# A change to a kernel

A Trainium2 kernel in raw Bass. Each change is traced through the code before it is run; then its result is given, and at the end why.

## The inputs

From the reference program:

~~~python
kernel_name = 'mk_seq_preln_d1_jaxref_r8_412ad1'
_drawn_inputs = setup_inputs
def setup_inputs(seed: int=0):
    np.random.seed(seed)
    _w = jnp.asarray
    def _L0_attn_setup():
        import jax, jax.numpy as jnp
        import numpy as np
        HIDDEN = 256
        N_HEADS = 16
        HEAD_DIM = HIDDEN // N_HEADS
        def rotate_half(x):
            x1, x2 = jnp.split(x, 2, axis=-1)
            return jnp.concatenate([-x2, x1], axis=-1)
        key = jax.random.key(seed)
        k0, k1, k2, k3, k4 = jax.random.split(key, 5)
        B, S = (1, 256)
        scale = 1.0 / np.sqrt(HIDDEN)
        return {'hidden_states': jax.random.normal(k0, (B, S, HIDDEN), dtype=jnp.float32), 'Wq': jax.random.normal(k1, (HIDDEN, HIDDEN), dtype=jnp.float32) * scale, 'Wk': jax.random.normal(k2, (HIDDEN, HIDDEN), dtype=jnp.float32) * scale, 'Wv': jax.random.normal(k3, (HIDDEN, HIDDEN), dtype=jnp.float32) * scale, 'Wo': jax.random.normal(k4, (HIDDEN, HIDDEN), dtype=jnp.float32) * scale, 'gate': jnp.zeros((1, N_HEADS, 1, 1), dtype=jnp.float32)}
    _L0_attn_in = _L0_attn_setup()
    def _L0_ffn_setup():
        import jax, jax.numpy as jnp
        import numpy as np
        B, S, H, F, E, K = (2, 128, 256, 688, 8, 2)
        key = jax.random.key(seed)
        k0, k1, k2, k3, k4 = jax.random.split(key, 5)
        x = jax.random.normal(k0, (B, S, H), dtype=jnp.float32)
        router_w = jax.random.normal(k1, (E, H), dtype=jnp.float32) * 0.02
        gate_w = jax.random.normal(k2, (E, F, H), dtype=jnp.float32) * 0.02
        up_w = jax.random.normal(k3, (E, F, H), dtype=jnp.float32) * 0.02
        down_w = jax.random.normal(k4, (E, H, F), dtype=jnp.float32) * 0.02
        return {'x': x, 'router_w': router_w, 'gate_w': gate_w, 'up_w': up_w, 'down_w': down_w}
    _L0_ffn_in = _L0_ffn_setup()
    _d = {'L0_attn_hidden_states': _L0_attn_in['hidden_states'], 'L0_attn_Wq': _L0_attn_in['Wq'], 'L0_attn_Wk': _L0_attn_in['Wk'], 'L0_attn_Wv': _L0_attn_in['Wv'], 'L0_attn_Wo': _L0_attn_in['Wo'], 'L0_attn_gate': _L0_attn_in['gate'], 'L0_ffn_router_w': _L0_ffn_in['router_w'], 'L0_ffn_gate_w': _L0_ffn_in['gate_w'], 'L0_ffn_up_w': _L0_ffn_in['up_w'], 'L0_ffn_down_w': _L0_ffn_in['down_w']}
    _x0 = _d['L0_attn_hidden_states']
    _d['L0_attn_hidden_states'] = jax.random.normal(jax.random.fold_in(jax.random.key(seed), 1), (1, 1024, 256), dtype=_x0.dtype)
    del _x0
    return _d
def setup_inputs(seed=0):
    import zlib
    import numpy as np
    out = dict(_drawn_inputs(seed))
    spreads = {'L0_attn_gate': (0.0, 0.8)}
    factors = {'L0_ffn_router_w': 3.276,
     'L0_ffn_gate_w': 2.879,
     'L0_ffn_up_w': 2.855,
     'L0_ffn_down_w': 2.86}
    for name, (base, spread) in spreads.items():
        noise = np.random.default_rng([zlib.crc32(name.encode()), seed]).standard_normal(out[name].shape)
        drawn = base * np.exp(spread * noise) if base else spread * noise
        out[name] = jnp.asarray(drawn.astype(out[name].dtype))
    for name, factor in factors.items():
        out[name] = (out[name] * factor).astype(out[name].dtype)
    return out
~~~

## The kernel

This version passes the check below. Parts that the changes do not touch are left out, as marked.

~~~python
from contextlib import ExitStack
import concourse.bass as bass
from concourse import mybir
from concourse.alu_op_type import AluOpType as ALU
import numpy as np
ACT = mybir.ActivationFunctionType
F32, BF16, U32, I32 = mybir.dt.float32, mybir.dt.bfloat16, mybir.dt.uint32, mybir.dt.int32
AX = mybir.AxisListType
P = 128
T, H, NH = 1024, 256, 16
HD = H // NH
TT, HB = T // P, H // P
HALF = T // 2
E, F, K = 8, 688, 2
FB = [P, P, P, P, 88, 88]
# ... lines 16 to 22 stand in the diff
NQ = NH // 4
UNITS = 2 * NQ
STEPS = 32
GROUPS = 6
QPART = [0, 0, 1, 1, 0, 2]
KPART = [0, 1, 0, 1, 2, 0]
# ... lines 29 to 31 left out
C_ID, C_MASK, C_TRI, C_LTI, C_J, C_IOTA = 0, 128, 256, 384, 448, 512
C_EVEN = C_IOTA + E
C_ROW0 = C_EVEN + PAIRS
C_PAD = C_ROW0 + NTILE + 1
C_TOK = C_PAD + 1
C_LIST = C_TOK + TT
C_TAU = C_LIST + E
NCONST = C_TAU + (NTILE + 1) * E
def constants():
    c = np.zeros((P, NCONST), np.float32)
    p = np.arange(P)
    c[:, C_ID:C_ID + P] = np.eye(P)
    c[:, C_MASK:C_MASK + P] = p[:, None] // HD == p[None] // HD
    c[:, C_TRI:C_TRI + P] = p[:, None] < p[None]
    e = np.arange(E)
# ... lines 47 to 54 stand in the diff
    c[:, C_TAU:] = np.repeat(np.arange(NTILE + 1), E)
    inv_freq = np.float32(1) / np.float32(10000) ** (np.arange(0, H, 2, dtype=np.float32) / np.float32(H))
    angle = inv_freq[:, None] * np.arange(T, dtype=np.float32)[None]
    return c, np.stack([np.cos(angle), np.sin(angle)], 1).astype(np.float32)
def block_kernel(nc, x_d, w_d, rope_d, const_d, gate_d, router_d, gu_d, dn_d, out_d):
    ctx = ExitStack()
    with ctx:
        WORDS = 53200
        mem = ctx.enter_context(nc.sbuf_tensor("mem", [P, WORDS], F32))
        psum = ctx.enter_context(nc.psum_tensor("psum", [P, 8, 512], F32))
        def words(at, *shape, dt=F32, parts=P):
            n = int(np.prod(shape))
# ... lines 67 to 76 left out
        xn = words(G, TT, H)
        kfeat_tok = words(G, TT, H)
        xnT = words(G + 2048, HB, T)
        qfeat = words(G + 2048, HB, T)
        rope = words(G + 4096, 2, T)
        relu = words(G + 4096, HB, T)
        wqkv = words(G + 6144, 3, HB, H)
        kT = words(G + 7680, HB, T)
        qT = words(G + 9728, HB, T)
        parts = words(G + 11776, 2, 3, HB, T, dt=BF16)
        tmp = words(G + 17920, 4, HALF)
        kfeat = words(G + 19968, HB, T)
# ... lines 89 to 93 left out
        dn = words(A, len(FB), E, H)
        kst = words(A, NQ, 4, T, dt=BF16)
# ... lines 96 to 99 left out
        def keep(*shape, dt=F32, parts=P):
            n = int(np.prod(shape))
            n = n if dt != BF16 else (n + 1) // 2
            v = words(at[0], *shape, dt=dt, parts=parts)
            at[0] += n
            return v
        x = keep(TT, H)
        b_v = at[0]
        v = keep(TT, HB, P + 8)
        vst = keep(2, TT, 4, 32)
        lin = keep(TT, H)
        b_end = at[0]
        comb = keep(4, H)
        wo = keep(HB, H)
        const = keep(NCONST)
        xn2 = keep(4, K, ROW)
        ident_b = keep(P, dt=BF16)
        state = keep(HB, P + 8)
        stat = keep(TT, 6)
        mv = keep(TT, 2)
        rstd = keep(TT)
# ... lines 121 to 124 left out
        half_c = keep(TT)
# ... lines 126 to 136 left out
        topi = keep(4, 8, dt=U32)
        topf = keep(4, K)
        onehot = keep(K, 4, E)
        chosen = keep(TT, E, dt=BF16)
        tri_b = keep(P, dt=BF16)
        ones_b = keep(P, dt=BF16)
# ... lines 143 to 145 left out
        cnt = keep(E)
        cmp = keep(E, E)
        tiles = keep(E)
        cum = keep(E)
        base = keep(E)
        pos = keep(4, E)
        sel = keep(K, 4, E)
        slot_f = keep(K, 4)
        slot = keep(2, K, 4, dt=U32)
        tau = keep(NTILE + 1, E)
        tau_n = keep(NTILE + 1, E)
# ... lines 157 to 164 stand in the diff
        pairs_i = keep(2, dt=I32)
        meta = keep(2, 2, dt=U32)
# ... lines 167 to 177 stand in the diff
        parts_d = nc.dram_tensor("parts_d", [2, 3, H, T], BF16).ap()
        xg_d = nc.dram_tensor("xg_d", [NSLOT, ROW], F32).ap()
        sum_d = nc.dram_tensor("sum_d", [T + P, H], F32).ap()
        def sem(name):
            return ctx.enter_context(nc.semaphore(name))
        x_in = [sem(f"x_in{i}") for i in range(4)]
        w_in = [sem(f"w_in{i}") for i in range(3)]
        rope_in, ident_in, const_in, gate_in, wo_in, router_in = (sem(n) for n in
            ("rope_in", "ident_in", "const_in", "gate_in", "wo_in", "router_in"))
        ones_set, kst_set, xg_set, xg_filled = (sem(n) for n in ("ones_set", "kst_set", "xg_set", "xg_filled"))
        identb_ready = sem("identb_ready")
        dve_step = sem("dve_step")
        var_ready, rstd_ready, xn_ready, xnT_ps, xnT_ready = (sem(n) for n in
            ("var_ready", "rstd_ready", "xn_ready", "xnT_ps", "xnT_ready"))
        qk_ps, rope_mul, rope_ready = sem("qk_ps"), sem("rope_mul"), sem("rope_ready")
        hi_ready, res_ready, mid_ready, lo_ready = (sem(n) for n in ("hi_ready", "res_ready", "mid_ready", "lo_ready"))
        part_out = [[sem(f"part_out{i}_{s}") for s in range(3)] for i in range(4)]
        v_ps, v_ready = sem("v_ps"), sem("v_ready")
        neg_ready, relu_ready, nexp_ready, feat_ready = (sem(n) for n in
            ("neg_ready", "relu_ready", "nexp_ready", "feat_ready"))
        kft_ps, kft_ready, st_ps, st_ready, lin_ps, lin_ready = (sem(n) for n in
            ("kft_ps", "kft_ready", "st_ps", "st_ready", "lin_ps", "lin_ready"))
        gexp_ready, gate_ready = sem("gexp_ready"), sem("gate_ready")
        k_in, q_in = sem("k_in"), sem("q_in")
        k0_in = sem("k0_in")
        sc_ps, max_ready, mhl_ready, mT_ps, mT_ready, mrow_in = (sem(n) for n in
            ("sc_ps", "max_ready", "mhl_ready", "mT_ps", "mT_ready", "mrow_in"))
        sct_ps, exp_ready, av_ps, osb_ready, v_staged = (sem(n) for n in
            ("sct_ps", "exp_ready", "av_ps", "osb_ready", "v_staged"))
# ... lines 207 to 215 stand in the diff
            ("xgT_ps", "xgT_ready", "gu_ps", "silu_ready", "hid_ready"))
        hidT_ps, hidT_ready, y_ps, y_ready, y_taken, y_added = (sem(n) for n in
            ("hidT_ps", "hidT_ready", "y_ps", "y_ready", "y_taken", "y_added"))
        out_done = sem("out_done")
        QK_IDX = [(0, 0), (0, 1), (1, 0), (1, 1)]
        x_v = x_d.rearrange("o (n p) h -> p (o n) h", p=P)
# ... lines 222 to 225 left out
        ALL = STEPS * UNITS
# ... lines 227 to 235 left out
        LIN = [list(range(g, min(g + 3, HB * TT))) for g in range(0, HB * TT, 3)]
# ... lines 237 to 239 left out
        LAST = STEPS * (UNITS - 1)
        def score_bank(n, t):
            return n % 4 if isinstance(n, int) and n >= LAST else 4 + t % 2
        POST = {NQ * STEPS + n: w for n, w in {
            13: (0, "combT", 0), 14: (0, "copy", 0), 15: (0, "combT", 1), 16: (0, "copy", 1),
            18: (0, "wo", 0), 19: (0, "add", 0), 27: (0, "wo", 1), 28: (0, "add", 1), 31: (0, "norm", 0),
# ... lines 246 to 254 left out
        def _(sp):
            for i in range(4):
                sp.dma_start(x[:, 2 * i:2 * i + 2, :], x_v[:, 2 * i:2 * i + 2, :]).then_inc(x_in[i], 16)
                if i == 0:
                    sp.dma_start(ident, const_d[:, 0:P]).then_inc(ident_in, 16)
            sp.dma_start(const[:, P:], const_d[:, P:]).then_inc(const_in, 16)
            sp.dma_start(wqkv[:, 1], w_d[:, 1]).then_inc(w_in[1], 16)
            sp.dma_start(wo, w_d[:, 3]).then_inc(wo_in, 16)
            sp.dma_start(router, router_d).then_inc(router_in, 16)
            def parts_out(i):
                w, hf = QK_IDX[i]
                for s, ready in enumerate((hi_ready, mid_ready, lo_ready)):
                    sp.wait_ge(ready, i + 1)
                    sp.dma_start(pv[w, s][:, :, cols(hf)], parts[:, w, s, :, cols(hf)]).then_inc(part_out[i][s], 16)
            def k_stack(qd, done):
                for g in range(GROUPS):
                    src = parts_d[0, KPART[g]].rearrange("(q j r) t -> q r j t", j=4, r=HD)[qd]
                    sp.dma_start(kst[g * HD:(g + 1) * HD, qd], src).then_inc(done, 16)
            def q_stack(qd, hf, sl, groups=range(GROUPS)):
                for g in groups:
                    src = parts_d[1, QPART[g]].rearrange("(q j r) t -> q r j t", j=4, r=HD)[qd]
                    sp.dma_start(qst[g * HD:(g + 1) * HD, sl], src[:, :, cols(hf)]).then_inc(q_in, 16)
            def max_rows(u, sl):
                sp.wait_ge(mT_ready, u + 1)
                for s in range(2):
                    dst = qst[SROWS + s:SROWS + s + 1, sl].rearrange("p j q -> p (j q)")
                    sp.dma_start(dst, mT[16 * s:16 * s + 16]).then_inc(mrow_in, 16)
            parts_out(0)
            parts_out(1)
            for i in range(2):
                for s in range(3):
                    sp.wait_ge(part_out[i][s], 16)
            k_stack(0, k0_in)
            parts_out(2)
            for s in range(3):
                sp.wait_ge(part_out[2][s], 16)
                q_stack(0, 0, 0, [g for g in range(GROUPS) if QPART[g] == s])
            for qd in range(1, NQ):
                k_stack(qd, k_in)
                sp.wait_ge(k_in, 16 * GROUPS * qd)
                sp.wait_ge(q_in, 16 * GROUPS * qd)
                q_stack(qd, 0, qd)
            parts_out(3)
            for s in range(3):
                sp.wait_ge(part_out[3][s], 16)
            max_rows(0, 0)
            max_rows(1, 1)
            with sp.Fori(1, NQ + 1) as u:
                sp.wait_ge(exp_ready, STEPS * u)
                sp.wait_ge(q_in, 16 * GROUPS * (u + 3))
                q_stack(u - 1, 1, (u + 3) % 4)
# ... lines 306 to 323 stand in the diff
                with sp.If_lt(sp.to_reg(i), pairs):
                    for r in (1, 2):
                        t = 2 * i + r
                        sp.wait_ge(xgT_ready, t)
                        load_xg(t + 1, (r + 1) % 2)
            sp.wait_ge(y_added, 32 * pairs + 16 * left + 16)
            sp.dma_start(out_d.rearrange("o (p n) h -> p (o n h)", p=P),
                         sum_d[0:T].rearrange("(p n) h -> p (n h)", p=P)).then_inc(out_done, 16)
            sp.wait_ge(out_done, 16)
        @block.gpsimd
        def _(pool):
# ... lines 335 to 343 left out
            two = float(np.array(0xBF80BF80, np.uint32).view(np.float32))
            pool.wait_ge(rstd_ready, 4)
            pool.memset(mem[SROWS:SROWS + 2, A:A + 2 * NQ * T], two).then_inc(kst_set, 1)
            pool.wait_ge(kst_set, 1)
            for i, (w, hf) in enumerate(QK_IDX):
                o, c = (kT, qT)[w], cols(hf)
                pool.wait_ge(rope_mul, i + 1)
                nc.gpsimd.tensor_tensor(o[:, 0, c], tmp[:, 0], tmp[:, 1], ALU.subtract)
                nc.gpsimd.tensor_tensor(o[:, 1, c], tmp[:, 2], tmp[:, 3], ALU.add).then_inc(rope_ready, 1)
            tv = tmp.rearrange("p (b h) c -> p b (h c)", b=HB)
            for i, dst in enumerate((kfeat, qfeat)):
# ... lines 355 to 358 left out
                nc.gpsimd.tensor_tensor(dst, relu, tv, ALU.add).then_inc(feat_ready, 1)
            def stage_v(u, sl, qd):
                c = qd % 2 * 4 * HD
                src = v[:, :, qd // 2, c:c + 4 * HD].rearrange("p n (j c) -> p n j c", c=HD)
                nc.gpsimd.tensor_copy(vst[:, sl, :, :, 0:HD], src).then_inc(v_staged, 1)
# ... lines 364 to 371 left out
            def fill(lo, hi):
                pool.dma_start(xg_d[lo:hi].rearrange("(n p) h -> p n h", p=P),
                               xn2[:, 0, 0:1].to_broadcast([P, (hi - lo) // P, ROW])).then_inc(xg_filled, 16)
            for e in range(E):
                for m in range(2):
                    pool.wait_ge(av_ps, 4 * (e - e % 2) + 2 * (e % 2) + m + 1)
                    if m == 0:
                        fill(e * T, (e + 1) * T)
                    elif e < E - 1:
                        pool.dma_start(gu[:, e], gu_d[:, e]).then_inc(gu_in, 16)
                    else:
                        fill(E * T, NSLOT)
                if e in (2, 4, 6):
                    u = e // 2 + 1
                    stage_v(u, u % 2, u % NQ)
            pool.wait_ge(av_ps, 8 * NQ)
            stage_v(NQ + 1, (NQ + 1) % 2, 1)
            def scatter(hf):
                pool.wait_ge(slot_ready, hf + 1)
                for n in range(4):
# ... lines 392 to 398 stand in the diff
                stage_v(u, u % 2, u % NQ)
            pool.wait_ge(xg_filled, 16 * (E + 1))
            scatter(0)
            pool.wait_ge(sct_ps, ALL)
            for c, (o, n) in enumerate(zip(FO, FB)):
                pool.dma_start(dn[0:n, c], dn_d[o:o + n]).then_inc(dn_in, 16)
            reciprocal_root(slice(4, 8), 6)
            pool.wait_ge(lg_ps, 2)
            pool.dma_start(gu[:, E - 1], gu_d[:, E - 1]).then_inc(gu_in, 16)
            scatter(1)
            pool.wait_ge(sum_init, 48)
            def add_y(t, par):
# ... lines 411 to 413 left out
                pool.indirect_dma_start(
                    out=sum_d, out_offset=bass.IndirectOffsetOnAxis(ap=meta_y[:, par, 1:2], axis=0),
                    in_=yt[:, par], in_offset=None, compute_op=ALU.add).then_inc(y_added, 16)
            pool.wait_ge(expert_ready, 2)
            pairs = pool.value_load(pairs_i[0:1, 0:1], min_val=1, max_val=PAIRS)
            left = pool.value_load(pairs_i[0:1, 1:2], min_val=0, max_val=1)
            with pool.Fori(0, PAIRS) as i:
# ... lines 421 to 427 left out
        def _(act):
            act.dma_start(wqkv[:, 0], w_d[:, 0]).then_inc(w_in[0], 16)
            act.dma_start(gate, gate_d.to_broadcast([P, NH])).then_inc(gate_in, 16)
# ... lines 431 to 471 left out
            def second_exp(hf):
                act.wait_ge(top_ready, hf + 1)
                nc.scalar.activation(pw_e, pw_d, ACT.Exp).then_inc(pexp_ready, 1)
            def osb_copy(u, par):
                act.wait_ge(av_ps, 8 * u + 8)
                nc.scalar.copy(osb[:, par], psum[:, 6]).then_inc(osb_ready, 1)
# ... lines 478 to 498 left out
            def silu(t, par):
                act.wait_ge(gu_ps, t + 1)
                nc.scalar.activation(act_g[:, par].rearrange("p (b c) -> p b c", b=2),
                                     psum[:, 0:2, 0:FN], ACT.Silu).then_inc(silu_ready, 1)
            def weigh(t, par):
# ... lines 504 to 513 stand in the diff
                        t = 2 * i + r
                        silu(t, r % 2)
                        act.wait_ge(y_added, 32 * i)
                        weigh(t - 1, (r + 1) % 2)
            with act.If(left):
                silu(2 * pairs + 1, 1)
# ... lines 520 to 524 left out
        def _(dve):
            V = nc.vector
            chain = [0]
            def link(ins):
                chain[0] += 1
                ins.then_inc(dve_step, 1)
                dve.wait_ge(dve_step, chain[0])
            def spreads(lo, hi):
                for n in range(lo, hi):
                    ins = V.bn_aggr(mv[:, n], stat[:, n])
                link(ins)
                V.tensor_scalar(rstd[:, lo:hi], mv[:, lo:hi, 1], EPS, None, ALU.add).then_inc(var_ready, 1)
            def normalise(i):
                dve.wait_ge(rstd_ready, i + 1)
                for n in (2 * i, 2 * i + 1):
                    V.tensor_scalar(xn[:, n], x[:, n], mv[:, n, 0:1], rstd[:, n:n + 1],
                                    ALU.subtract, ALU.mult).then_inc(xn_ready, 1)
            for i in range(4):
# ... lines 543 to 545 left out
                link(ins)
# ... lines 547 to 552 left out
            V.tensor_copy(ident_b, ident).then_inc(identb_ready, 1)
            V.tensor_copy(tri_b, const[:, C_TRI:C_TRI + P])
            V.memset(ones_b, 1.0)
            V.memset(xn2[:, 0, 0, 0:H + 1], 0.0)
            V.tensor_copy(xn2[:, 0, 0, H + 1:ROW].bitcast(U32), const[:, C_PAD:C_PAD + 1]).then_inc(xg_set, 1)
            dve.wait_ge(gexp_ready, 1)
            link(V.tensor_scalar(gate_1, gate_e, 1.0, None, ALU.add))
            link(V.reciprocal(gate, gate_1))
            for k in range(2):
                V.tensor_copy(gate_2[:, k], gate)
            link(V.tensor_tensor(omg, gate, gate_e, ALU.mult))
            dve.wait_ge(rope_in, 16)
            def split(i):
                w, hf = QK_IDX[i]
                dve.wait_ge(hi_ready, i + 1)
                V.tensor_tensor(resid[:, i % 2], (kT, qT)[w][:, :, cols(hf)], parts[:, w, 0, :, cols(hf)],
                                ALU.subtract).then_inc(res_ready, 1)
                dve.wait_ge(mid_ready, i + 1)
                V.tensor_tensor(parts[:, w, 2, :, cols(hf)], resid[:, i % 2], parts[:, w, 1, :, cols(hf)],
                                ALU.subtract).then_inc(lo_ready, 1)
            for i, (w, hf) in enumerate(QK_IDX):
# ... lines 574 to 580 left out
                V.tensor_tensor(tmp[:, 3], psum[:, b], rope[:, 1, c], ALU.mult).then_inc(rope_mul, 1)
# ... lines 582 to 584 left out
            def score_side(i, t):
                u, s, _ = place(i, t)
                par, k, pair = t // STEPS % 2, s // 2, STEPS * i + t // 2
                if s % 2:
                    dve.wait_ge(sc_ps, pair + 1)
                    V.tensor_reduce(mx[:, par, k:k + 1], banks(2 * (k % 2), 2), AX.X, ALU.max).then_inc(max_ready, 1)
                if s == STEPS - 1:
                    dve.wait_ge(max_ready, pair + 1)
                    V.tensor_copy(mhl[:, 0], mx[:, par]).then_inc(mhl_ready, 1)
                    dve.wait_ge(mhl_ready, 2 * u + 1)
                    V.tensor_tensor(mhl[:, 1], mx[:, par], mhl[:, 0], ALU.subtract).then_inc(mhl_ready, 1)
# ... lines 596 to 607 left out
            def mask_state():
                dve.wait_ge(st_ps, 2)
                src = psum[:, 4, 0:HB * LW].rearrange("p (b c) -> p b c", b=HB)
                mask = const[:, C_MASK:C_MASK + P]
                V.tensor_tensor(state[:, :, 0:P], src[:, :, 0:P], mask.unsqueeze(1).to_broadcast([P, HB, P]), ALU.mult)
                V.tensor_tensor(state[:, :, P:], src[:, :, P:], mask[:, 0:P:HD].unsqueeze(1).to_broadcast([P, HB, 8]),
                                ALU.mult).then_inc(st_ready, 1)
            def lin_scale(j):
# ... lines 616 to 618 left out
                link(V.reciprocal(lin_r[:, 0:m], src[:, :, P:]))
                g = gate_2.rearrange("p a (b h) -> p (a b) h", h=8)[:, g0 % HB:g0 % HB + m]
                link(V.tensor_tensor(lin_g[:, 0:m], lin_r[:, 0:m], g, ALU.mult))
                V.tensor_tensor(lin.rearrange("p n (b h c) -> p (n b) h c", b=HB, c=HD)[:, g0:g0 + m],
                                src[:, :, 0:P].rearrange("p g (h c) -> p g h c", c=HD),
                                lin_g[:, 0:m].unsqueeze(3).to_broadcast([P, m, 8, HD]), ALU.mult).then_inc(lin_ready, 1)
# ... lines 625 to 635 left out
            def mix(u, qd, hf):
# ... lines 637 to 641 left out
                V.tensor_tensor(den_g, den_r, om.unsqueeze(1).to_broadcast([P, 4, 4]), ALU.mult).then_inc(oT_read, 1)
                dve.wait_ge(oT_read, 4 * u + 2)
                dst = comb.rearrange("p n (q c) -> p q n c", q=NQ)[:, qd]
                V.tensor_tensor(dst.rearrange("p n (j c) -> p n j c", c=HD), o[:, :, :, 0:HD],
                                den_g.unsqueeze(3).to_broadcast([P, 4, 4, HD]), ALU.mult).then_inc(oT_read, 1)
                dve.wait_ge(oT_read, 4 * u + 3)
                src = lin[:, 4 * hf:4 * hf + 4].rearrange("p n (q c) -> p q n c", q=NQ)[:, qd]
                V.tensor_tensor(dst, dst, src, ALU.add).then_inc(oT_read, 1)
            def add_x(hf, n):
                dve.wait_ge(wo_ps, 2 * hf + n + 1)
                c = slice(4 * hf + 2 * n, 4 * hf + 2 * n + 2)
                V.tensor_tensor(x[:, c], x[:, c], psum[:, bank(hf, 2 + n)].rearrange("p (n c) -> p n c", n=2),
                                ALU.add).then_inc(x2_ready, 1)
                dve.wait_ge(x2_ready, 2 * hf + n + 1)
                for m in range(c.start, c.stop):
                    ins = V.bn_stats(stat[:, m], x[:, m])
                if n == 1:
                    link(ins)
# ... lines 660 to 666 stand in the diff
                    for n in range(4):
                        m = 4 * hf + n
                        V.tensor_scalar(xn2[:, n, k, 0:H], x[:, m], mv[:, m, 0:1], rstd[:, m:m + 1],
                                        ALU.subtract, ALU.mult).then_inc(xn2_ready, 1)
            def choose(hf):
                dve.wait_ge(lg_ps, hf + 1)
                V.tensor_copy(lg, psum[:, bank(hf, 6), 0:4 * E].rearrange("p (n e) -> p n e", e=E)).then_inc(lg_read, 1)
                dve.wait_ge(lg_read, hf + 1)
                for n in range(4):
                    ins = V.max(top[:, n], lg[:, n])
                link(ins)
                V.tensor_tensor(pw_d, top[:, :, 1], top[:, :, 0], ALU.subtract).then_inc(top_ready, 1)
                for n in range(4):
                    ins = V.max_index(topi[:, n], top[:, n], lg[:, n])
                link(ins)
                link(V.tensor_copy(topf, topi[:, :, 0:K]))
                iota = const[:, C_IOTA:C_IOTA + E].unsqueeze(1).to_broadcast([P, 4, E])
                for k in range(K):
                    ins = V.tensor_tensor(onehot[:, k], topf[:, :, k:k + 1].to_broadcast([P, 4, E]), iota, ALU.is_equal)
                link(ins)
                V.tensor_tensor(chosen[:, 4 * hf:4 * hf + 4], onehot[:, 0], onehot[:, 1], ALU.add).then_inc(chosen_ready, 1)
            def place_rows(hf):
                dve.wait_ge(pexp_ready, hf + 1)
                link(V.tensor_scalar(pw_s, pw_e, 1.0, None, ALU.add))
                link(V.reciprocal(xn2[:, :, 0, H], pw_s))
                V.tensor_tensor(xn2[:, :, 1, H], xn2[:, :, 0, H], pw_e, ALU.mult)
                for k in range(K):
                    V.tensor_copy(xn2[:, :, k, H + 1].bitcast(U32), const[:, C_TOK + 4 * hf:C_TOK + 4 * hf + 4])
                dve.wait_ge(rank_ps, hf + 1)
                link(V.tensor_tensor(pos, psum[:, bank(hf, 7), 0:4 * E].rearrange("p (n e) -> p n e", e=E),
                                     const[:, C_LIST:C_LIST + E].unsqueeze(1).to_broadcast([P, 4, E]), ALU.add))
                for k in range(K):
                    ins = V.tensor_tensor(sel[:, k], onehot[:, k], pos, ALU.mult)
# ... lines 700 to 705 stand in the diff
                    lin_scale(3 + t // 2)
                if not (isinstance(n, int) and n + LEAD >= ALL):
                    score_side(i, t + LEAD)
                elif n + LEAD == ALL + 5:
                    max_turned(UNITS - 1)
                if r == 10 and t > 10:
                    unit = u - 1
                    mix(unit, (u + 3) % NQ, 0 if not isinstance(n, int) or unit < NQ else 1)
                if isinstance(n, int) and n in POST:
                    _, f, k = POST[n]
                    if f == "add":
                        add_x(0, k)
                        if k == 1:
                            spreads(0, 4)
                    if f == "norm":
                        second_norm(0)
# ... lines 722 to 741 stand in the diff
            link(V.tensor_reduce(pairs_f, even, AX.X, ALU.add))
# ... lines 743 to 763 stand in the diff
                                act_g[:, par].rearrange("p (b c) -> p b c", b=2),
                                psum[:, 2:4, 0:FN], ALU.mult).then_inc(hid_ready, 1)
            def hidT_copy(t, par):
                dve.wait_ge(hidT_ps, t + 1)
                V.tensor_copy(hidT[:, par, 0:4], psum[:, 4].rearrange("p (c t) -> p c t", c=4))
                V.tensor_copy(hidT[0:FB[4], par, 4:6], psum[0:FB[4], 5, 0:2 * P].rearrange("p (c t) -> p c t", c=2)
                              ).then_inc(hidT_ready, 1)
# ... lines 771 to 780 stand in the diff
                dve.wait_ge(y_added, 16 * (t - 1))
                dve.wait_ge(xgT_ready, t + 1)
                V.tensor_copy(meta_y[:, par], meta[:, par])
            with dve.Fori(0, PAIRS) as i:
                with dve.If_lt(dve.to_reg(i), pairs):
                    for r in (1, 2):
                        t = 2 * i + r
                        take_meta(t, r % 2)
                        xgT_copy(t + 1, (r + 1) % 2)
# ... lines 790 to 796 left out
        def _(pe):
            def mm(*a, **k):
                return nc.tensor.matmul(*a, **k)
            pe.wait_ge(ident_in, 16)
            for hf in range(2):
                pe.wait_ge(xn_ready, 4 * hf + 4)
                for b in range(HB):
                    for n in range(4):
                        ins = nc.tensor.transpose(psum[:, 2 * hf + b, n * P:(n + 1) * P],
                                                  xn[:, 4 * hf + n, b * P:(b + 1) * P], ident)
                    ins.then_inc(xnT_ps, 1)
            for i, (w, hf) in enumerate(QK_IDX):
# ... lines 809 to 812 left out
                for o in range(HB):
                    for b in range(HB):
                        ins = mm(psum[:, 4 + 2 * (i % 2) + o], wqkv[:, w, b, o * P:(o + 1) * P],
# ... lines 816 to 819 left out
            for n in range(TT):
                for b in range(HB):
                    ins = mm(psum[:, n // 2, (n % 2) * H:(n % 2 + 1) * H], xnT[:, b, n * P:(n + 1) * P],
# ... lines 823 to 825 left out
            def lin_turn(b, g):
                pe.wait_ge(feat_ready, 1)
                pe.wait_ge(rope_mul, 4)
                for n in range(4):
                    ins = nc.tensor.transpose(psum[:, 4 + 2 * b + g, n * P:(n + 1) * P],
                                              kfeat[:, b, (4 * g + n) * P:(4 * g + n + 1) * P], ident)
                ins.then_inc(kft_ps, 1)
            def lin_state(b):
                pe.wait_ge(kft_ready, 2 * b + 2)
                pe.wait_ge(ones_set, 2)
                for n in range(TT):
                    ins = mm(psum[:, 4, b * LW:(b + 1) * LW], kfeat_tok[:, n, b * P:(b + 1) * P], v[:, n, b],
# ... lines 838 to 869 left out
            def score_t(i, t):
# ... lines 871 to 876 left out
                elif isinstance(n, int) and n >= LAST:
                    pe.wait_ge(max_ready, STEPS // 2 * UNITS)
# ... lines 879 to 882 left out
            def product(i, g):
                u, kb = 2 * i + g // 8, g % 8
                pe.wait_ge(exp_ready, 2 * STEPS * i + 4 * g + 4)
                if kb == 0:
                    if g:
                        pe.wait_ge(osb_ready, u)
                    pe.wait_ge(v_staged, u + 1)
# ... lines 890 to 893 left out
            def turn_o(u, par):
                pe.wait_ge(osb_ready, u + 1)
                pe.wait_ge(mT_ready, u + 2 if not isinstance(u, int) else min(u + 2, UNITS))
                if isinstance(u, int) and u == NQ:
                    pe.wait_ge(x2_ready, 2)
                if isinstance(u, int) and u == NQ + 1:
                    pe.wait_ge(slot_ready, 1)
# ... lines 901 to 903 left out
            def project(hf, k, blocks):
                for n in range(2):
                    for b in blocks:
                        ins = mm(psum[:, bank(hf, 2 + k), n * H:(n + 1) * H],
# ... lines 908 to 910 left out
            def post(hf, f, k):
                if f == "combT":
# ... lines 913 to 919 left out
                    for n in range(4):
                        ins = nc.tensor.transpose(psum[:, bank(hf, k), n * P:(n + 1) * P],
                                                  comb[:, n, k * P:(k + 1) * P], ident)
# ... lines 923 to 932 left out
                if f == "xn2T":
# ... lines 934 to 937 left out
                    for n in range(4):
                        ins = nc.tensor.transpose(psum[:, bank(hf, 4 + b), n * P:(n + 1) * P],
                                                  xn2[:, n, 0, b * P:(b + 1) * P], ident)
                    ins.then_inc(xn2T_ps, 1)
                if f == "logits":
                    pe.wait_ge(xn2T_ready, 2 * hf + 2)
                    pe.wait_ge(router_in, 16)
                    for n in range(4):
                        for b in range(HB):
                            ins = mm(psum[:, bank(hf, 6), n * E:(n + 1) * E], xn2T[:, b, n * P:(n + 1) * P],
                                     router[:, b], start=(b == 0), stop=(b == HB - 1))
                    ins.then_inc(lg_ps, 1)
                if f == "rank":
                    if not hf:
                        pe.wait_ge(mT_ready, NQ + 3)
                    pe.wait_ge(chosen_ready, hf + 1)
                    o = psum[:, bank(hf, 7), 0:4 * E]
                    c = chosen[:, 4 * hf:4 * hf + 4].rearrange("p n e -> p (n e)")
                    mm(o, tri_b, c, start=True, stop=False)
                    for n in range(4 * hf + 3):
                        m = max(n - 4 * hf + 1, 0)
# ... lines 959 to 967 stand in the diff
            pe.wait_ge(v_ready, 4)
            pe.wait_ge(k0_in, 16 * GROUPS)
            for s in range(LEAD):
                score(0, s)
                if s in (20, 22, 24, 26):
# ... lines 973 to 982 left out
            def steps(i, t):
# ... lines 984 to 995 left out
                if (t + LEAD) % STEPS == 3:
                    m = 2 * i + (t + LEAD) // STEPS - 1
                    if not (isinstance(n, int) and n + LEAD > ALL + 3):
                        pe.wait_ge(oT_read, 4 * (m - 1))
                        pe.wait_ge(lin_ready, 6)
                        if isinstance(m, int) and m == NQ + 1:
                            pe.wait_ge(x2_ready, 1)
                        if isinstance(m, int) and m == NQ + 2:
                            pe.wait_ge(lg_read, 1)
# ... lines 1005 to 1018 stand in the diff
                return pe.value_load(ex_i[0:1, bass.ts(t, 1)], min_val=0, max_val=E - 1)
            def gate_up(t, par, e, first=False):
                pe.wait_ge(xgT_ready, t + 1)
                if not first:
                    pe.wait_ge(hid_ready, t)
                for c in range(4):
                    for b in range(HB):
# ... lines 1026 to 1036 stand in the diff
                    ins = nc.tensor.transpose(psum[0:n, 4 + c // 4, (c % 4) * P:(c % 4 + 1) * P],
                                              hid[:, par, o:o + n], ident)
                ins.then_inc(hidT_ps, 1)
            def down(t, par, e):
                pe.wait_ge(hidT_ready, t + 1)
                pe.wait_ge(y_ready, t)
                for c, n in enumerate(FB):
# ... lines 1044 to 1058 stand in the diff
                    for r in (1, 2):
                        t = 2 * i + r
                        gate_up(t, r % 2, load_expert(t))
                        turn_x((r + 1) % 2, i + 2)
                        down(t - 1, (r + 1) % 2, load_expert(t - 1))
                        turn_hidden(t, r % 2)
            with pe.If(left):
                gate_up(2 * pairs + 1, 1, load_expert(2 * pairs + 1))
            down(2 * pairs, 0, load_expert(2 * pairs))
            with pe.If(left):
                turn_hidden(2 * pairs + 1, 1)
                down(2 * pairs + 1, 1, load_expert(2 * pairs + 1))
def kernel(**inputs):
    from concourse import bacc
    from concourse.bass_utils import run_bass_kernel_spmd
    f = {n.removeprefix("L0_"): np.asarray(a) for n, a in inputs.items()}
    rows = lambda w: w.T.reshape(HB, P, -1).transpose(1, 0, 2)
    weights = np.stack([rows(f[n]) for n in ("attn_Wk", "attn_Wq", "attn_Wv", "attn_Wo")], 1)
    gate_up = np.concatenate([f["ffn_gate_w"], f["ffn_up_w"]], 1)
    const, rope = constants()
    arrays = {
# ... lines 1080 to 1082 left out
        "const": const,
        "gate": f["attn_gate"].reshape(1, NH),
        "router": rows(f["ffn_router_w"]),
        "gate_up": gate_up.transpose(2, 0, 1).reshape(HB, P, E, 2 * F).transpose(1, 2, 0, 3),
        "down": f["ffn_down_w"].transpose(2, 0, 1),
    }
    arrays = {n: np.ascontiguousarray(a) for n, a in arrays.items()}
# ... lines 1090 to 1092 left out
    args.append(nc.dram_tensor("out", [1, T, H], F32, kind="ExternalOutput").ap())
    block_kernel(nc, *args)
    return run_bass_kernel_spmd(nc, [arrays], core_ids=[0]).results[0]["out"]
~~~

## The check

Each version is built for the chip and then run in the instruction-level simulator with its race detector on. The run must end, and the outputs must be finite and agree with the reference within bounds. A version can fail by a data race, a semaphore race, a deadlock, NaN or inf, wrong values, a read of memory that it has not written, or a refusal by the build. The simulator fills memory that was never written with NaN and refuses most reads of bytes that still belong to an earlier tile.

## Change 1, to the kernel above

~~~diff
--- before.py
+++ after.py
@@ -16,7 +16,8 @@
 FO = [sum(FB[:i]) for i in range(len(FB))]
 FN = F // 2
 NTILE = (K * T + E * (P - 1)) // P
-PAIRS = (NTILE - 1) // 2
+EARLY = 2
+PAIRS = (EARLY + NTILE - 1) // 2
 NSLOT = (E * T) + P
 ROW = H + 2
 EPS = 1e-5
@@ -47,8 +48,8 @@
     c[:, C_LTI:C_LTI + E * E] = (e[None] <= e[:, None]).reshape(-1)
     c[:, C_J:C_J + E * E] = np.tile(np.arange(T // P) * P, E)
     c[:, C_IOTA:C_IOTA + E] = e
-    c[:, C_EVEN:C_EVEN + PAIRS] = 2 * np.arange(1, PAIRS + 1) + 1
-    c[:, C_ROW0:C_ROW0 + NTILE + 1] = P * np.arange(NTILE + 1)
+    c[:, C_EVEN:C_EVEN + PAIRS] = 2 * np.arange(1, PAIRS + 1) + 1 - EARLY
+    c[:, C_ROW0:C_ROW0 + NTILE + 1] = np.arange(NTILE + 1)
     c[:, C_PAD] = T + p
     c[:, C_TOK:C_TOK + TT] = np.arange(TT) * P + p[:, None]
     c[:, C_LIST:C_LIST + E] = e * T
@@ -157,8 +158,15 @@
         ex_f = keep(NTILE + 1)
         ex_n = keep(NTILE + 1)
         ex_r = keep(NTILE + 1)
-        ex_i = keep(NTILE + 1, dt=I32)
-        row_i = keep(NTILE + 1, dt=I32)
+        ex_i = keep(EARLY + NTILE + 1, dt=I32)
+        row_i = keep(EARLY + NTILE + 1, dt=I32)
+        full = keep(E)
+        cum_0 = keep(E)
+        take = keep(E + 1)
+        left_tiles = keep(E)
+        delta = keep(E)
+        tau_0 = keep(EARLY, E)
+        ex_0 = keep(EARLY)
         even = keep(PAIRS)
         pairs_f = keep(1)
         left_f = keep(1)
@@ -167,11 +175,11 @@
         meta_y = keep(2, 2, dt=U32)
         assert at[0] <= WORDS, at[0]
         at[0] = b_v
+        xg = keep(2, ROW)
+        xgT = keep(2, HB, P)
         act_g = keep(2, F)
         hid = keep(2, F)
         hidT = keep(2, len(FB), P)
-        xg = keep(2, ROW)
-        xgT = keep(2, HB, P)
         yt = keep(2, H)
         assert at[0] <= b_end, at[0] - b_end
         ident = const[:, C_ID:C_ID + P]
@@ -207,9 +215,9 @@
         oT_ps, oT_read, mix_ready = sem("oT_ps"), sem("oT_read"), sem("mix_ready")
         combT_ps, combT_ready, wo_ps, x2_ready, xn2_ready, row_ready, xn2T_ps, xn2T_ready = (sem(n) for n in
             ("combT_ps", "combT_ready", "wo_ps", "x2_ready", "xn2_ready", "row_ready", "xn2T_ps", "xn2T_ready"))
-        lg_ps, lg_read, top_ready, pexp_ready, chosen_ready, rank_ps, slot_ready, expert_ready = (sem(n) for n in
-            ("lg_ps", "lg_read", "top_ready", "pexp_ready", "chosen_ready", "rank_ps", "slot_ready", "expert_ready"))
-        sum_init, scattered = sem("sum_init"), sem("scattered")
+        lg_ps, lg_read, top_ready, pexp_ready, chosen_ready, rank_ps, slot_ready, early_ready, expert_ready = (sem(n) for n in
+            ("lg_ps", "lg_read", "top_ready", "pexp_ready", "chosen_ready", "rank_ps", "slot_ready", "early_ready", "expert_ready"))
+        sum_init, scattered = sem("sum_init"), [sem("scattered0"), sem("scattered1")]
         gu_in, dn_in = sem("gu_in"), sem("dn_in")
         xg_in = [sem("xg_in0"), sem("xg_in1")]
         xgT_ps, xgT_ready, gu_ps, silu_ready, hid_ready = (sem(n) for n in
@@ -306,18 +314,23 @@
                 max_rows(u + 1, (u + 1) % 4)
             max_rows(6, 2)
             max_rows(7, 3)
-            for hf in range(2):
+            def start_sum(hf):
                 sp.wait_ge(x2_ready, 2 * hf + 2)
                 sp.dma_start(sum_d[hf * HALF:(hf + 1) * HALF].rearrange("(n p) h -> p n h", p=P),
                              x[:, 4 * hf:4 * hf + 4]).then_inc(sum_init, 16)
-            sp.dma_start(sum_d[T:], x[:, 0]).then_inc(sum_init, 16)
-            sp.wait_ge(scattered, 16 * K * TT)
-            sp.wait_ge(expert_ready, 2)
             def load_xg(t, par):
                 row = sp.value_load(row_i[0:1, bass.ts(t, 1)], min_val=0, max_val=E * T)
                 sp.dma_start(xg[:, par], xg_d[bass.ds(row, P), :]).then_inc(xg_in[par], 16)
-            load_xg(0, 0)
-            load_xg(1, 1)
+            start_sum(0)
+            sp.dma_start(sum_d[T:], x[:, 0]).then_inc(sum_init, 16)
+            sp.wait_ge(v_staged, UNITS)
+            sp.wait_ge(early_ready, 2)
+            sp.wait_ge(scattered[0], 16 * K * 4)
+            for t in range(EARLY):
+                load_xg(t, t)
+            start_sum(1)
+            sp.wait_ge(scattered[1], 16 * K * 4)
+            sp.wait_ge(expert_ready, 2)
             pairs = sp.value_load(pairs_i[0:1, 0:1], min_val=1, max_val=PAIRS)
             left = sp.value_load(pairs_i[0:1, 1:2], min_val=0, max_val=1)
             with sp.Fori(0, PAIRS) as i:
@@ -392,7 +405,7 @@
                     for k in range(K):
                         pool.indirect_dma_start(
                             out=xg_d, out_offset=bass.IndirectOffsetOnAxis(ap=slot[:, hf, k, n:n + 1], axis=0),
-                            in_=xn2[:, n, k], in_offset=None).then_inc(scattered, 16)
+                            in_=xn2[:, n, k], in_offset=None).then_inc(scattered[hf], 16)
             reciprocal_root(slice(0, 4), 5)
             for u in (UNITS - 2, UNITS - 1):
                 pool.wait_ge(av_ps, 8 * (u - 1))
@@ -504,10 +517,10 @@
                 act.wait_ge(y_ps, t + 1)
                 nc.scalar.activation(yt[:, par], psum[:, 6, 0:H], ACT.Copy,
                                      scale=meta_y[:, par, 0:1].bitcast(F32)).then_inc(y_ready, 1)
+            silu(0, 0)
             act.wait_ge(expert_ready, 2)
             pairs = act.value_load(pairs_i[0:1, 0:1], min_val=1, max_val=PAIRS)
             left = act.value_load(pairs_i[0:1, 1:2], min_val=0, max_val=1)
-            silu(0, 0)
             with act.Fori(0, PAIRS) as i:
                 with act.If_lt(act.to_reg(i), pairs):
                     for r in (1, 2):
@@ -660,7 +673,7 @@
             def second_norm(hf):
                 dve.wait_ge(rstd_ready, 5 + hf)
                 if hf:
-                    dve.wait_ge(scattered, 16 * K * 4)
+                    dve.wait_ge(scattered[0], 16 * K * 4)
                 else:
                     dve.wait_ge(xg_filled, 16 * (E + 1))
                 for k in range(K):
@@ -700,6 +713,22 @@
                 link(ins)
                 link(V.tensor_reduce(slot_f, sel, AX.X, ALU.add))
                 V.tensor_copy(slot[:, hf], slot_f).then_inc(slot_ready, 1)
+            def early_tiles():
+                but_last = const[:, C_LTI + (E - 2) * E:C_LTI + (E - 1) * E]
+                link(V.tensor_copy(cnt, psum[:, 7, 4 * E:5 * E]))
+                link(V.scalar_tensor_tensor(out=full, in0=cnt, scalar=float(P), in1=but_last,
+                                            op0=ALU.is_ge, op1=ALU.mult))
+                link(V.tensor_tensor(cmp, full.unsqueeze(1).to_broadcast([P, E, E]),
+                                     const[:, C_LTI:C_LTI + E * E].rearrange("p (e j) -> p e j", e=E), ALU.mult))
+                link(V.tensor_reduce(cum_0, cmp, AX.X, ALU.add))
+                V.memset(take[:, E:], 0.0)
+                V.scalar_tensor_tensor(out=take[:, 0:E], in0=cum_0, scalar=float(EARLY), in1=full,
+                                       op0=ALU.is_le, op1=ALU.mult)
+                link(V.tensor_tensor(tau_0, cum_0.unsqueeze(1).to_broadcast([P, EARLY, E]),
+                                     const[:, C_TAU:C_TAU + EARLY * E].rearrange("p (n e) -> p n e", e=E), ALU.is_le))
+                link(V.tensor_reduce(ex_0, tau_0, AX.X, ALU.add))
+                V.tensor_scalar(ex_i[:, 0:EARLY], ex_0, float(E - 2), None, ALU.min).then_inc(early_ready, 1)
+                V.tensor_scalar(row_i[:, 0:EARLY], ex_0, float(T), None, ALU.mult).then_inc(early_ready, 1)
             def steps(i, t):
                 u, r, n = place(i, t)
                 if t in (2, 4):
@@ -722,20 +751,32 @@
                     if f == "choose":
                         choose(0)
                     if f == "place":
+                        early_tiles()
                         place_rows(0)
+            def xgT_copy(t, par):
+                dve.wait_ge(xgT_ps, t + 1)
+                V.tensor_copy(meta[:, par], xg[:, par, H:ROW].bitcast(U32))
+                V.tensor_copy(xgT[:, par], psum[:, 7, 0:HB * P].rearrange("p (b c) -> p b c", b=HB)).then_inc(xgT_ready, 1)
             attention(dve, steps)
             mix(UNITS - 1, NQ - 1, 1)
+            xgT_copy(0, 0)
             add_x(1, 0)
             add_x(1, 1)
             spreads(4, 8)
+            dve.wait_ge(xgT_ready, 1)
+            V.tensor_copy(meta_y[:, 0], meta[:, 0])
+            xgT_copy(1, 1)
             second_norm(1)
             choose(1)
             place_rows(1)
-            link(V.tensor_copy(cnt, psum[:, 0, 0:E]))
+            link(V.tensor_copy(cnt, psum[:, 5, 0:E]))
             link(V.tensor_tensor(cmp, cnt.unsqueeze(2).to_broadcast([P, E, E]),
                                  const[:, C_J:C_J + E * E].rearrange("p (e j) -> p e j", e=E), ALU.is_gt))
             link(V.tensor_reduce(tiles, cmp, AX.X, ALU.add))
-            link(V.tensor_tensor(cmp, tiles.unsqueeze(1).to_broadcast([P, E, E]),
+            V.scalar_tensor_tensor(out=delta, in0=take[:, 1:E + 1], scalar=float(TT), in1=tiles,
+                                   op0=ALU.add, op1=ALU.subtract)
+            link(V.tensor_tensor(left_tiles, tiles, take[:, 0:E], ALU.subtract))
+            link(V.tensor_tensor(cmp, left_tiles.unsqueeze(1).to_broadcast([P, E, E]),
                                  const[:, C_LTI:C_LTI + E * E].rearrange("p (e j) -> p e j", e=E), ALU.mult))
             link(V.tensor_reduce(cum, cmp, AX.X, ALU.add))
             link(V.tensor_tensor(even, cum[:, E - 1:E].to_broadcast([P, PAIRS]), const[:, C_EVEN:C_EVEN + PAIRS], ALU.is_ge))
@@ -743,21 +784,16 @@
             V.tensor_copy(pairs_i[:, 0:1], pairs_f)
             link(V.scalar_tensor_tensor(out=left_f, in0=pairs_f, scalar=-2.0, in1=cum[:, E - 1:E],
                                         op0=ALU.mult, op1=ALU.add))
-            V.tensor_scalar(pairs_i[:, 1:2], left_f, -1.0, None, ALU.add)
+            V.tensor_scalar(pairs_i[:, 1:2], left_f, float(EARLY - 1), None, ALU.add)
             link(V.tensor_tensor(tau, cum.unsqueeze(1).to_broadcast([P, NTILE + 1, E]),
                                  const[:, C_TAU:].rearrange("p (n e) -> p n e", e=E), ALU.is_le))
             V.tensor_reduce(ex_f, tau, AX.X, ALU.add)
-            link(V.tensor_tensor(tau_n, tau, tiles.unsqueeze(1).to_broadcast([P, NTILE + 1, E]), ALU.mult))
+            link(V.tensor_tensor(tau_n, tau, delta.unsqueeze(1).to_broadcast([P, NTILE + 1, E]), ALU.mult))
             link(V.tensor_reduce(ex_n, tau_n, AX.X, ALU.add))
-            V.tensor_scalar(ex_i, ex_f, float(E - 1), None, ALU.min).then_inc(expert_ready, 1)
-            link(V.scalar_tensor_tensor(out=ex_r, in0=ex_n, scalar=-float(P), in1=const[:, C_ROW0:C_ROW0 + NTILE + 1],
-                                        op0=ALU.mult, op1=ALU.add))
-            link(V.scalar_tensor_tensor(out=ex_n, in0=ex_f, scalar=float(T), in1=ex_r, op0=ALU.mult, op1=ALU.add))
-            V.tensor_scalar(row_i, ex_n, float(E * T), None, ALU.min).then_inc(expert_ready, 1)
-            def xgT_copy(t, par):
-                dve.wait_ge(xgT_ps, t + 1)
-                V.tensor_copy(meta[:, par], xg[:, par, H:ROW].bitcast(U32))
-                V.tensor_copy(xgT[:, par], psum[:, 7, 0:HB * P].rearrange("p (b c) -> p b c", b=HB)).then_inc(xgT_ready, 1)
+            V.tensor_scalar(ex_i[:, EARLY:], ex_f, float(E - 1), None, ALU.min).then_inc(expert_ready, 1)
+            link(V.scalar_tensor_tensor(out=ex_r, in0=ex_n, scalar=take[:, 0:1], in1=const[:, C_ROW0:C_ROW0 + NTILE + 1],
+                                        op0=ALU.add, op1=ALU.add))
+            V.tensor_scalar(row_i[:, EARLY:], ex_r, float(P), float(E * T), ALU.mult, ALU.min).then_inc(expert_ready, 1)
             def hidden(t, par):
                 dve.wait_ge(silu_ready, t + 1)
                 V.tensor_tensor(hid[:, par].rearrange("p (b c) -> p b c", b=2),
@@ -771,10 +807,6 @@
             dve.wait_ge(expert_ready, 2)
             pairs = dve.value_load(pairs_i[0:1, 0:1], min_val=1, max_val=PAIRS)
             left = dve.value_load(pairs_i[0:1, 1:2], min_val=0, max_val=1)
-            xgT_copy(0, 0)
-            dve.wait_ge(xgT_ready, 1)
-            V.tensor_copy(meta_y[:, 0], meta[:, 0])
-            xgT_copy(1, 1)
             hidden(0, 0)
             hidT_copy(0, 0)
             def take_meta(t, par):
@@ -959,9 +991,9 @@
                         ins = mm(o[:, m * E:].rearrange("p (n e) -> p n e", e=E), ones_b,
                                  chosen[:, n:n + 1].to_broadcast([P, 4 - m, E]), start=False,
                                  stop=(n == 4 * hf + 2))
-                    if hf:
-                        for n in range(TT):
-                            ins = mm(psum[:, 0, 0:E], ones_b, chosen[:, n], start=(n == 0), stop=(n == TT - 1))
+                    o = psum[:, 5, 0:E] if hf else psum[:, 7, 4 * E:5 * E]
+                    for n in range(4 * hf + 4):
+                        ins = mm(o, ones_b, chosen[:, n], start=(n == 0), stop=(n == 4 * hf + 3))
                     ins.then_inc(rank_ps, 1)
             pe.wait_ge(kst_set, 1)
             pe.wait_ge(identb_ready, 1)
@@ -1005,14 +1037,22 @@
                         turn_max(m)
                 if isinstance(n, int) and n in POST:
                     post(*POST[n])
+            def turn_x(par, loads):
+                pe.wait_ge(xg_in[par], 16 * loads)
+                for b in range(HB):
+                    ins = nc.tensor.transpose(psum[:, 7, b * P:(b + 1) * P], xg[:, par, b * P:(b + 1) * P], ident)
+                ins.then_inc(xgT_ps, 1)
             attention(pe, steps)
             product(NQ // 2, NQ * STEPS // 4 - 1)
             pe.wait_ge(oT_read, 4 * (UNITS - 1))
             turn_o(UNITS - 1, 1)
             post(1, "combT", 1)
+            turn_x(0, 1)
             pe.wait_ge(combT_ready, 4)
             for k in range(2):
                 project(1, k, (1,)).then_inc(wo_ps, 1)
+            pe.wait_ge(xgT_ready, 1)
+            turn_x(1, 1)
             for f, k in (("xn2T", 2), ("xn2T", 3), ("logits", 0), ("rank", 0)):
                 post(1, f, k)
             def load_expert(t):
@@ -1026,11 +1066,6 @@
                         ins = mm(psum[:, c, 0:FN], xgT[:, par, b], gu[:, e, b, c * FN:(c + 1) * FN],
                                  start=(b == 0), stop=(b == HB - 1))
                 ins.then_inc(gu_ps, 1)
-            def turn_x(par, loads):
-                pe.wait_ge(xg_in[par], 16 * loads)
-                for b in range(HB):
-                    ins = nc.tensor.transpose(psum[:, 7, b * P:(b + 1) * P], xg[:, par, b * P:(b + 1) * P], ident)
-                ins.then_inc(xgT_ps, 1)
             def turn_hidden(t, par):
                 pe.wait_ge(hid_ready, t + 1)
                 for c, (o, n) in enumerate(zip(FO, FB)):
@@ -1044,15 +1079,14 @@
                     ins = mm(psum[:, 6, 0:H], hidT[0:n, par, c], dn[0:n, c, e], start=(c == 0),
                              stop=(c == len(FB) - 1))
                 ins.then_inc(y_ps, 1)
+            pe.wait_ge(early_ready, 2)
+            pe.wait_ge(gu_in, 16 * (E - 1))
+            gate_up(0, 0, load_expert(0), first=True)
             pe.wait_ge(expert_ready, 2)
             pairs = pe.value_load(pairs_i[0:1, 0:1], min_val=1, max_val=PAIRS)
             left = pe.value_load(pairs_i[0:1, 1:2], min_val=0, max_val=1)
-            turn_x(0, 1)
-            pe.wait_ge(xgT_ready, 1)
-            turn_x(1, 1)
+            turn_hidden(0, 0)
             pe.wait_ge(gu_in, 16 * E)
-            gate_up(0, 0, load_expert(0), first=True)
-            turn_hidden(0, 0)
             pe.wait_ge(dn_in, 16 * len(FB))
             with pe.Fori(0, PAIRS) as i:
                 with pe.If_lt(pe.to_reg(i), pairs):
~~~

### Trace

1. Hunks in order.
 - `EARLY = 2`; `PAIRS` goes from 11 to (2+23-1)//2 = 12.
 - `C_EVEN` is shifted and `C_ROW0` is now in tile units.
 - `ex_i` and `row_i` grow to 26 words, with new small tiles `full` to `ex_0`.
 - `xg` and `xgT` move to the start of the `v` region.
 - New semaphore `early_ready`; `scattered` is split in two.
 - SP loads tiles 0 and 1 early; ACT runs `silu(0, 0)` before `expert_ready`.
 - DVE gains `early_tiles` (reads PSUM bank 7, columns 32:40), early `xgT_copy` calls and new row arithmetic; `cnt` now comes from bank 5.
 - PE `rank` writes counts for both halves; `turn_x` and `gate_up(0)` move up, the latter behind `gu_in` 112.

2. Index arithmetic. N = 2 + sum(left_tiles). `even` counts i with cum ≥ 2i-1, so N ≥ 2i+1. `left` = cum - 2*pairs + 1 = N - 2*pairs - 1, which is 0 or 1. N is at most 25, so pairs is at most 12. The last load is t+1 = 25, inside 26 words. These agree.

3. Early selection. Row E-2 of `C_LTI` is one for j ≤ 6. `ex_0[n]` counts experts with cum_0 ≤ n, so it is the (n+1)-th full expert, or 8 if there is none. Then row = 8*1024 is the pad tile and `ex_i` clips to 6. `row_i` max equals `max_val=E * T`. Experts 0..6 need only seven weight loads.

4. Remaining rows. The wanted tile row is n + 8e - sum_{j<e}(tiles-take) + take[e]. The code gives n + take[0] + sum_{j<e}(take[j+1] + 8 - tiles[j]), which is the same. `take[8]` gets its memset. `delta` is unlinked but precedes the linked `left_tiles` on DVE, whose completion is waited for before use. For e = 8 the `min` gives 8192.

5. Overlays. `xg` and `xgT` take 516 + 512 = 1028 words, inside `v` (8*2*136 = 2176). Does anybody still read `v`? `sp.wait_ge(v_staged, UNITS)` needs eight `stage_v` calls. The printed ones are u = 2, 3, 4, 5, 6, 7; those for 0 and 1 are in left-out lines. The last is behind `av_ps` 48, later on PE than `lin_state`. `act_g` spans words 1028..2404 and reaches `vst`, but it is written after `gu_ps`, which follows every product on PE. `hidT` (3780..5316) overlaps `lin`, and DVE writes it after `mix` and the `link` waits that follow it. These close.

6. DRAM. `load_xg` for tiles 0 and 1 is issued before SP waits for `scatter(1)`. Does that scatter write the same rows? A taken expert has at least 128 first-half rows, so second-half positions start at 128 or later. The bytes are disjoint. `scattered[0]` reaches 4*2*16 = 128, matching the waits by SP and DVE. `scattered[1]` likewise.

7. Deadlock. DVE waits `xgT_ps` 1 right after `mix(7)`. PE issues `turn_x(0, 1)` before waiting `combT_ready` 4, and SP needs only first-half events for the load. PE then waits `xgT_ready` 1, which DVE gives after `add_x` and `spreads` are issued or before. SP's `start_sum(1)` follows the loads. No cycle appears.

8. Banks at the tail. `rank` for hf 1 writes bank 5 after `chosen_ready` 2, so the projection there has been read by `add_x(1, 0)`. `gate_up(0)` writes banks 0 to 3: `combT_ready` 4 and `chosen_ready` 2 (after both `add_x`) cover the old readers. Bank 7 is next rewritten by `turn_x` in the loop, after `xgT_ready` 2, which `xgT_copy(1, 1)` gives. `turn_hidden` touches bank 5 only after `expert_ready`, after the `cnt` copy. These close.

9. The first-half count. PE `rank` writes `psum[:, 7, 4 * E:5 * E]` and then does `ins.then_inc(rank_ps, 1)`. DVE at "place" runs `early_tiles()` first, and its first reader is `link(V.tensor_copy(cnt, psum[:, 7, 4 * E:5 * E]))`. The only wait for this, `dve.wait_ge(rank_ps, hf + 1)`, stands inside `place_rows(0)`, after `early_tiles` has finished. Nothing in `early_tiles` waits for PE; `link` orders DVE alone.

10. Could another wait order it? DVE's `score_side` waits `sc_ps` on odd s only, and PE issues the score of a step before its `post`. An `sc_ps` wait at a step after `rank` would cover it; one at the same step would not. The exact keys of "rank" and "place" are in left-out lines. The bounds are tight: `rank` waits `mT_ready` 7, so it comes after `turn_max(6)` at step 227 - LEAD, and `turn_o(5)` waits `slot_ready` 1 ahead of `mix(5)` at step 202. LEAD is at least 27, so "rank" and "place" fit within about three steps. With "place" one step behind "rank" at even s, DVE can read bank 7 while PE writes it. The Trainium skill's PSUM page says engines on one bank × quadrant need a semaphore guard by bank, as the chip does not arbitrate.

11. `gu_in`. PE waits 112, while Pool issues `gu[:, E - 1]` after `lg_ps` 2, which can precede that wait, so its 16 can be in flight on the same semaphore. Can it fill the count for an unfinished load? The Trainium skill's DMA page warns of two DMAs sharing one semaphore. Pool did wait `xg_filled` 144 beforehand, and the last fill was issued behind loads 0..6 on the same SWDGE queue. Strongly ordered increments on all 16 engines make those loads landed by then. No wait names them, so a strict detector may still object, but bytes look safe.

12. `scalar=take[:, 0:1]` is a legal [P, 1] operand and `silu(0, 0)` needs only `gu_ps` 1. The extra constants and tiles come to about 65 words; the total cannot be formed.

13. Weighing. Arithmetic, overlays and order at the tail hold. The unguarded read of bank 7 in step 9 is met first, before the shared `gu_in` count of step 11. The forecast is a data race between PE's count matmuls and DVE's copy, less than certain because a score wait could order them.

Verdict before the run: it fails with a data race (chance of passing: 36 in 100).

### Result

The version passed the check.

## Why change 1 passed

A near version failed with a data race:

~~~text
RaceCondition: Single-core race (core 0)
WRITE(mem) without proper synchronization with prior op WRITE(mem) which is DVE instruction #280, but this WRITE is only synchronized with DVE instructions through #279.
Prior Instruction I-1994 : DVE Memset wait:S[dve_step]>=33 out=[dt.float32@mem_set+52885:[[53200, 128], [1, 9]]] mode=Const constant=0 
[cut]
~~~

From that version to this one:

~~~diff
--- before.py
+++ after.py
@@ -722,5 +722,5 @@
                                      const[:, C_LTI:C_LTI + E * E].rearrange("p (e j) -> p e j", e=E), ALU.mult))
                 link(V.tensor_reduce(cum_0, cmp, AX.X, ALU.add))
-                V.memset(take, 0.0)
+                V.memset(take[:, E:], 0.0)
                 V.scalar_tensor_tensor(out=take[:, 0:E], in0=cum_0, scalar=float(EARLY), in1=full,
                                        op0=ALU.is_le, op1=ALU.mult)
~~~

The easiest place to break is the pair in `early_tiles` that fills `take`. `V.memset(take[:, E:], 0.0)` carries no `link`, and the next DVE instruction writes `out=take[:, 0:E]`. The memset covers only word 8 and the other covers words 0 to 7, so no byte is written twice.

The near version had `V.memset(take, 0.0)`, which is nine words wide. The message shows that write as `[1, 9]`, DVE instruction #280, and says the later WRITE is synchronized with DVE only through #279. It does not print the later instruction; likely it is the `scalar_tensor_tensor` into `take[:, 0:E]`. The deciding rule comes from the message: the checker wants a completed wait or an explicit drain between two overlapping DVE writes, even though both are on DVE's own queue. The Trainium skill's Vector engine page says that the DRAIN does not make a same-engine read-after-write safe; it does not settle this write-after-write case.

Later readers of `take` come after the linked `tau_0` instruction, whose wait follows both writes on the in-order queue. The read of `psum[:, 7, 4 * E:5 * E]` before `dve.wait_ge(rank_ps, hf + 1)` drew no objection in this run. Its order depends on left-out `POST` entries; likely an earlier `sc_ps` wait supplies it. What a chip would do is not run.

The trace in hindsight. Steps 9 and 10 turned a missing local wait into a finding. Step 9 is right that no `rank_ps` wait stands before the `cnt` copy, but step 10 itself names the `sc_ps` wait that could order it.

Its tightness argument is reversed. `LEAD` of at least 27 makes 227 - LEAD at most 200, so the span up to step 202 is at least two steps (three with both ends counted), which is a lower limit and not an upper one. The code `if s in (20, 22, 24, 26)` inside `for s in range(LEAD)` gives only that lower limit. Nothing printed put "place" one step behind "rank", so the race was possible but not shown.

Step 4 passed the delicate line with "`take[8]` gets its memset" and never compared the extents of two neighbouring unlinked writes, 8:9 and 0:8. Step 7 is loose: `xgT_copy(0, 0)` stands before both `add_x` calls, so `xgT_ready` 1 never waits for them. Its clause that SP needs only first-half events for the load is false: SP first passes `max_rows(7, 3)`, which waits `mT_ready` 8, and `sp.wait_ge(v_staged, UNITS)`, whose last increment stands behind `av_ps` 48. PE reaches those events before `turn_x(0, 1)`, so no cycle follows. Step 11's possible objection over `gu_in` did not occur in this run.

To carry over. When a change adds unlinked DVE writes to one small tile, compare their exact extents, because this checker reports overlapping writes with no wait between them. A bound of the form "at least" on a lead does not show that two steps lie close together.
